# A change to a kernel

A Trainium2 kernel in raw Bass. Each change is traced through the code before it is run; then its result is given, and at the end why.

## The inputs

From the reference program:

~~~python
kernel_name = 'mk_hybrid_d1_jaxref_r4_7b079f'
~~~

The reference program's inputs, by name, type and shape:

~~~text
L0_attn_a_hidden_states: float32 [8, 1024, 256]
L0_attn_a_W_share: float32 [256, 16]
L0_attn_a_b_share: float32 [16]
L0_attn_a_Wq: float32 [256, 0]
L0_attn_a_bq: float32 [0]
L0_attn_a_Wk: float32 [256, 0]
L0_attn_a_bk: float32 [0]
L0_attn_a_Wv: float32 [256, 256]
L0_attn_a_bv: float32 [256]
L0_attn_a_Wo: float32 [256, 256]
L0_attn_a_bo: float32 [256]
L0_attn_b_W_kv: float32 [256, 64]
L0_attn_b_g_kv: float32 [64]
L0_attn_b_W_kdec: float32 [64, 256]
L0_attn_b_W_vdec: float32 [64, 256]
L0_attn_b_W_q: float32 [256, 128]
L0_attn_b_W_qdec: float32 [128, 256]
L0_attn_b_W_krope: float32 [256, 512]
L0_attn_b_W_qrope: float32 [128, 512]
L0_attn_b_W_o: float32 [256, 256]
L0_ffn_w_gate: float32 [704, 256]
L0_ffn_w_up: float32 [704, 256]
L0_ffn_w_down: float32 [256, 704]
~~~

## The kernel

This version passes the check below. Parts that the changes do not touch are left out, as marked.

~~~python
import numpy as np
from contextlib import ExitStack
import concourse.bass as bass
from concourse import mybir
from concourse.alu_op_type import AluOpType as ALU
F32 = mybir.dt.float32
F16 = mybir.dt.float16
BF16 = mybir.dt.bfloat16
I32 = mybir.dt.int32
ACT = mybir.ActivationFunctionType
AX = mybir.AxisListType
P = 128
NB, T, C = 8, 1024, 256
NT = T // P
KC = C // P
DS = 16
H, DH, DR = 16, 16, 32
G = 4
RKV, RQ = 64, 128
HID = 704
HH = HID // 2
# ... lines 22 to 32 left out
X_UP, W_UP = 2.0 ** 6, 2.0 ** 8
DOWN = 1.0 / (X_UP * W_UP)
M_CHUNKS = [(qt, c) for qt in range(NT) for c in range(qt // 4 + 1)]
E_CHUNKS = [(kt, c) for kt in range(NT) for c in range(kt // 4, 2)]
NCH = len(E_CHUNKS)
# ... lines 38 to 41 left out
T_UNITS = ([("M", i) for i in range(G * NCH)] + [("N", 0)] + [("E", i) for i in range(G * NCH)] +
           [("O", 0), ("O", 1)])
class Chain:
# ... lines 45 to 51 left out
    def step(self, ins):
        self.go(ins)
        self.wait()
def side_by_side(*programs):
# ... lines 56 to 61 stand in the diff
    for p in programs:
        for t in p:
# ... lines 64 to 80 stand in the diff
        t += 1.0
        if first and k in (1, 5):
            pair.append(t)
# ... lines 84 to 97 stand in the diff
    with ctx:
        def sb(name, shape, dt=F32):
            return ctx.enter_context(nc.sbuf_tensor(name, shape, dt))
        def sem(name):
            return ctx.enter_context(nc.semaphore(name))
        WGU = [sb(n, [P, KC, 2 * HID], F16) for n in ("WGU_hi", "WGU_lo")]
        WD = [sb(n, [P, 6, C], F16) for n in ("WD_hi", "WD_lo")]
        WSH = sb("WSH", [P, KC, P])
        WV = sb("WV", [P, KC, C])
        WO = sb("WO", [P, KC, C])
# ... lines 108 to 121 left out
        BSH = sb("BSH", [P, 1])
# ... lines 123 to 130 left out
        XU = sb("XU", [P, NT, C])
        XV = sb("XV", [P, NT, C])
        XN = sb("XN", [P, NT, C])
        XT2 = sb("XT2", [P, 2, KC * 256])
# ... lines 135 to 140 left out
        CLQ = sb("CLQ", [RKV, T], F16)
        CHK = sb("CHK", [RKV, T], F16)
# ... lines 143 to 151 left out
        RDA = sb("RDA", [P, NT])
# ... lines 153 to 155 left out
        BIG = sb("BIG", [P, 12288])
# ... lines 157 to 159 left out
        PT = BIG[:, 8192:12288].rearrange("p (b s t) -> p b s t", b=2, s=G)
        OTB = BIG[:, 8192:9216]
        RAWG, RAWD = BIG[:, 0:11 * C], BIG[:, 11 * C:11 * C + 2 * HID]
        SC = sb("SC", [P, 6920])
        SH = SC[:, 0:1024]
        MROW = SC[:, 1024:1536].bitcast(F16)
        VA = SC[:, 1536:1536 + NT * 257].rearrange("p (t n) -> p t n", t=NT)
        YA = SC[:, 3592:3848]
        XNF = XN[:, :, :].rearrange("p t n -> p (t n)")
        PA_AT = []
        for kt, c in E_CHUNKS:
# ... lines 171 to 173 left out
        def pa(n):
            kt = E_CHUNKS[n][0]
            at = sum(T - P * k for k in range(kt)) + PA_AT[n][0] - P * kt
            w = PA_AT[n][1] - PA_AT[n][0]
            return PA1[:, at:at + w] if kt < 2 else PA2[:, at - 1920:at - 1920 + w]
# ... lines 179 to 190 left out
        RT = SC[:, 0:2048].rearrange("p (b n) -> p b n", b=4)
        RHI = [SC[:, 3848 + 1024 * i:4360 + 1024 * i].bitcast(F16) for i in range(2)]
        RLO = [SC[:, 4360 + 1024 * i:4872 + 1024 * i].bitcast(F16) for i in range(2)]
        CHI = [SC[:, 5896:6408].bitcast(F16), CHK[:, :]]
        CLO = [CLQ[:, :], SC[:, 6408:6920].bitcast(F16)]
        PS = ctx.enter_context(nc.psum_tensor("PS", [P, 8, 512], F32))
        B5, B6, B7 = PS[:, 5, :], PS[:, 6, :], PS[:, 7, :]
# ... lines 198 to 201 left out
        def psem(name):
            phase_sems.append(sem(name))
            return phase_sems[-1]
# ... lines 205 to 209 left out
        vec_chain = psem("vec_chain")
# ... lines 211 to 217 left out
        xt_psum = psem("xt_psum")
        xt_ready = psem("xt_ready")
        sh_psum = psem("sh_psum")
        sh_ready = psem("sh_ready")
        va_psum = psem("va_psum")
        va_ready = psem("va_ready")
        ones_ready = psem("ones_ready")
        bias_added = psem("bias_added")
# ... lines 226 to 231 left out
        ae_done = psem("ae_done")
        acausal_done = psem("acausal_done")
        apv_psum = psem("apv_psum")
        ya_ready = psem("ya_ready")
        yt_psum = psem("yt_psum")
        yt_ready = psem("yt_ready")
        o_psum = psem("o_psum")
        o_added = psem("o_added")
# ... lines 240 to 248 left out
        d_psum = psem("d_psum")
        d_added = psem("d_added")
# ... lines 251 to 259 left out
        pj_psum = psem("pj_psum")
# ... lines 261 to 266 stand in the diff
        m_done = psem("m_done")
        nm_ready = psem("nm_ready")
        nm_psum = psem("nm_psum")
        mrow_ready = psem("mrow_ready")
        e_psum = psem("e_psum")
        e_done = psem("e_done")
# ... lines 273 to 284 left out
        def weight_tiles(n):
            src = PS[:, n % 2, 0:C]
            if n < 11:
                cols = slice(n * P, (n + 1) * P)
# ... lines 289 to 291 left out
        def spread(ap, nb):
# ... lines 293 to 304 stand in the diff
            return ("ff", args, ff_times(*args[1:])[1] * FF_UNIT)
# ... lines 306 to 314 left out
        def run_phase(eng, p, group, todo, library):
            if "begin" in library:
# ... lines 317 to 323 stand in the diff
                    side.append(library[name](*args, t0, stretch * (FF_UNIT if name == "ff" else 1.0), before))
                t0 += stretch * length
# ... lines 326 to 332 stand in the diff
            phase_end(eng, 0)
            run_phase(eng, 1, None, [ATT_A], library)
            run_phase(eng, 2, None, [feed_forward(XU, ALL, True)], library)
            run_phase(eng, 3, None, [LATENTS, project_group(0, False)], library)
            for n in range(4):
                run_phase(eng, 4 + n, n, tasks(n, False, True), library)
            with eng.Fori(1, NB - 1):
                for n in range(4):
                    run_phase(eng, 8 + n, n, tasks(n, True, True), library)
            for n in range(4):
                run_phase(eng, 12 + n, n, tasks(n, True, False), library)
            run_phase(eng, 16, None, [OUT_B, feed_forward(XV, ALL, True)], library)
        @block.sync
        def _(sp):
# ... lines 347 to 363 left out
            def extras():
                sp.dma_start(QX[32:96, :], CLQ[:, :]).then_inc(extras_in, 16)
                for s in range(G):
                    sp.dma_start(KX[32 + 16 * s:48 + 16 * s, s, :],
                                 CHK[16 * s:16 * s + 16, :]).then_inc(extras_in, 16)
# ... lines 369 to 380 stand in the diff
                                         part[side][16 * s:16 * s + 16, :]).then_inc(stacked, 16)
                            n += 1
                assert n == STACK_DMAS, n
                sp.wait_ge(stacked, 16 * STACK_DMAS)
# ... lines 385 to 440 left out
        def _(pool):
            po = nc.gpsimd
            def prologue():
# ... lines 444 to 456 left out
                for a in range(2):
                    ch.go(po.memset(VB[:, a, :, :, DH:DH + 1], 1.0))
# ... lines 459 to 470 stand in the diff
                                             pattern=[[0, G], [1, P]],
                                             channel_multiplier=-1).then_inc(causal_done, 1)
            def att_a(t0, k, before):
                yield t0 + 12 * k
                pool.wait_ge(xn_ready, NT)
                po.memset(VA[:, :, C:C + 1], 1.0).then_inc(ones_ready, 1)
                po.tensor_tensor(XU[:, :, :], XU[:, :, :], BO[:, :].unsqueeze(1).broadcast_to([P, NT, C]),
# ... lines 478 to 488 stand in the diff
                        yield t0 + k * t
                        pool.wait_ge(xq_ready, i + 1)
                        cols = slice(512 * i, 512 * i + 512)
                        for j in range(2):
                            po.tensor_tensor(blocks(XQP[:, j, cols]), blocks(XQ[:, cols]),
                                             spread(BMX[:, i % 2, 3 + j, :], 32), ALU.mult).then_inc(xq_parts, 1)
                    elif kind == "hpool":
                        yield t0 + k * t
                        pool.wait_ge(hq_ready, i + 1)
                        if i >= 2:
                            pool.wait_ge(ht_psum, i - 1)
                        for j in range(2):
# ... lines 501 to 507 stand in the diff
            tr = nc.tensor.transpose
            def prologue():
# ... lines 510 to 518 left out
                for half in range(2):
                    for k0, m in HCH:
                        pe.wait_ge(w_copied, n - 1)
                        for j in range(2):
                            at = j * HID + half * HH + k0
                            last = tr(PS[0:m, n % 2, j * P:(j + 1) * P], RAWD[:, at:at + m], IDF[:, :])
                        last.then_inc(w_psum, 1)
# ... lines 526 to 541 stand in the diff
                    if diagonal:
                        pe.wait_ge(causal_done, kt + 1)
                    else:
                        pe.wait_ge(e_done, G * (n + 1))
                    for s in range(G):
                        last = mm(PS[32 * s:32 * s + 32, 3 + c, q0 - 512 * c:512], VB[:, g % 2, kt, s, :],
# ... lines 548 to 559 stand in the diff
                        w = k1 - k0
                        last = mm(o[:, 0:w], q[:, s, qt * P:(qt + 1) * P], kk[:, s, k0:k1],
# ... lines 562 to 586 left out
            def transpose_pair(p):
                pe.wait_ge(xn_ready, 2 * p + 2)
                if p >= 1:
                    pe.wait_ge(xt_ready, p)
                for j in range(2):
                    for k in range(KC):
                        at = (2 * p + j) * C + k * P
                        last = tr(B7[:, k * 256 + j * P:k * 256 + (j + 1) * P], XNF[:, at:at + P], IDF[:, :])
                last.then_inc(xt_psum, 1)
            def out_rows(qt, src, w, bank):
                for k in range(KC):
                    last = tr(bank[:, k * P:(k + 1) * P], src[:, k * P:(k + 1) * P], IDF[:, :])
                last.then_inc(yt_psum, 1)
            def out_product(qt, w, bank):
                pe.wait_ge(yt_ready, qt + 1)
                for k in range(KC):
                    last = mm(bank[:, 256:512], YTS[:, qt % 2, k * P:(k + 1) * P], w[:, k, :],
# ... lines 604 to 630 stand in the diff
                        pe.wait_ge(va_ready, 4)
                    if i >= 2:
                        pe.wait_ge(am_done, i - 1)
                    k0, k1, diagonal = m_range(qt, c)
                    w = k1 - k0
                    last = mm(o[:, 0:w], SH[:, qt * P:(qt + 1) * P], SH[:, k0:k1], start=True, stop=not diagonal)
# ... lines 637 to 647 stand in the diff
                        pe.wait_ge(am_done, NCH)
                    if n >= 2:
                        pe.wait_ge(ae_done, n - 1)
# ... lines 651 to 677 stand in the diff
                        yield t0 + qt * k
                        if qt >= 3:
# ... lines 680 to 686 stand in the diff
                def take7():
                    if used7:
                        pe.wait_ge(*used7.pop())
                for t, kind, i in ff_times(tiles, first)[0]:
# ... lines 691 to 728 left out
                    else:
# ... lines 730 to 737 left out
                        last.then_inc(d_psum, 1)
                        used7.append((d_added, i + 1))
            def latents(t0, kf, before):
# ... lines 741 to 747 stand in the diff
                            last = mm(B5[:, t * RKV:(t + 1) * RKV], XTB[:, k, t * P:(t + 1) * P], WKV[:, k, :],
                                      start=(k == 0), stop=(k == KC - 1))
                last.then_inc(kv_psum, 1)
                for half in range(2):
# ... lines 752 to 754 left out
                    for k in range(KC):
                        last = mm(B6, WQ[:, k, :], XTB[:, k, 512 * half:512 * half + 512],
# ... lines 757 to 770 stand in the diff
                yield t0
# ... lines 772 to 775 left out
                for u in range(8):
                    yield t0 + (1 + 1.4 * u) * kf
                    side, c, rope = u // 4, (u % 4) // 2, u % 2 == 0
                    cols = slice(512 * c, 512 * c + 512)
                    if u == 0:
                        pe.wait_ge(vb_ready, 1)
                    if rope:
# ... lines 783 to 787 left out
                        else:
                            for w, o in ((WKR, B5), (WKX, B6)):
                                for k in range(KC):
# ... lines 791 to 797 stand in the diff
            def following(task):
                def run(*args):
                    steps, before = task(*args), args[-1]
# ... lines 801 to 804 left out
                    elif name == "ff":
                        pe.wait_ge(h_ready, 2 * len(of[1]))
                        pe.wait_ge(d_added, len(of[1]))
                    elif name == "latents":
                        pe.wait_ge(kvn_ready, 1)
                        pe.wait_ge(qc_ready, 2)
# ... lines 811 to 817 stand in the diff
                               "ff": following(ff), "latents": following(latents),
                               "project": following(project)}, prologue)
        @block.scalar
        def _(act):
            ac = nc.scalar
            def prologue():
                for n in range(17):
                    act.wait_ge(w_psum, n + 1)
# ... lines 826 to 840 stand in the diff
                        act.wait_ge(pv_done, NCH)
                        for c in range(2):
                            ac.activation(OTB[:, 512 * c:512 * c + 512], PS[:, 3 + c, :],
                                          ACT.Copy).then_inc(ot_ready, 1)
# ... lines 845 to 849 left out
            def copy_yt(qt, bank):
                act.wait_ge(yt_psum, qt + 1)
                if qt >= 2:
                    act.wait_ge(o_psum, qt - 1)
# ... lines 854 to 888 stand in the diff
                        act.wait_ge(xt_psum, i + 1)
                        ac.activation(XQP[:, :, 512 * i:512 * i + 512], B7H.rearrange("p (h n) -> p h n", h=2),
                                      ACT.Copy).then_inc(xt_ready, 1)
# ... lines 892 to 903 left out
            def latents(t0, k, before):
# ... lines 905 to 913 left out
                ac.activation(SQ, B5, ACT.Square).then_inc(sq_ready, 1)
                for half in range(2):
                    yield t0 + (12.5 + half) * k
# ... lines 917 to 923 stand in the diff
            def project(g, beside, t0, k, before):
                yield t0 + 0.5 * k
                act.wait_ge(vb_psum, 1)
                ac.activation(VB[:, g % 2, :, :, 0:DH], B5.rearrange("p (t s d) -> p t s d", s=G, d=DH),
                              ACT.Copy).then_inc(vb_ready, 1)
# ... lines 929 to 935 stand in the diff
                    else:
                        act.wait_ge(pj_psum, u + 1)
                        if beside:
                            act.wait_ge(extras_in, 16 * 5)
                        ac.activation(CHI[side][0:64, cols], B7[0:64, :], ACT.Copy).then_inc(hi_ready, 1)
# ... lines 941 to 943 left out
        def _(dve):
            ve = nc.vector
            chain = [None]
            def step(ins):
                chain[0].step(ins)
# ... lines 949 to 956 left out
            def moments(xb, t0, dt):
                for t in range(NT):
                    yield t0 + dt * t / 12
                    chain[0].go(ve.bn_stats(ST6[:, t, :], xb[:, t, :]))
                yield t0 + dt * 8 / 12
                chain[0].wait()
                for t in range(NT):
                    chain[0].go(ve.bn_aggr(MV[:, t, :], ST6[:, t, :]))
                chain[0].wait()
                yield t0 + dt * 10 / 12
                step(ve.tensor_scalar(S8[:, 0, :], MV[:, :, 1], EPS_LN, None, ALU.add))
                rsqrt(S8[:, 0, :], S8[:, 1, :], S8[:, 2, :])
                ve.scalar_tensor_tensor(S8[:, 3, :], MV[:, :, 0], -1.0, S8[:, 1, :], ALU.mult,
                                        ALU.mult).then_inc(moments_ready, 1)
# ... lines 971 to 990 left out
            def prologue():
# ... lines 992 to 1011 left out
                for n in range(17):
                    dve.wait_ge(w_high, n + 1)
# ... lines 1014 to 1022 stand in the diff
                        dve.wait_ge(m_psum, i + 1)
                        out = NM[:, s, qt:qt + 1] if c == 0 else NM2[:, s, qt - 4:qt - 3]
                        ve.tensor_reduce(out, o[:, 0:k1 - k0], AX.X, ALU.max, negate=True).then_inc(m_done, 1)
# ... lines 1026 to 1031 stand in the diff
                                         DELTA[:, :].unsqueeze(2).broadcast_to([32, NT, P]),
                                         ALU.mult).then_inc(mrow_ready, 1)
                    elif kind == "O":
# ... lines 1035 to 1040 left out
                        ve.tensor_tensor(AO[:, 4 * i:4 * i + 4, 64 * g:64 * g + 64].rearrange("p t (s d) -> p t s d", d=DH),
                                         o4[:, :, :, 0:DH], RD[:, i, :, :].unsqueeze(3).broadcast_to([P, 4, G, DH]),
                                         ALU.mult).then_inc(ao_ready, 1)
            def att_a(t0, k, before):
                if before:
                    yield t0
# ... lines 1047 to 1097 stand in the diff
                        dve.wait_ge(xn_ready, 2 * i + 2)
# ... lines 1099 to 1104 left out
                    elif kind == "h":
# ... lines 1106 to 1118 left out
                        for tt in gen:
# ... lines 1120 to 1166 stand in the diff
                                "latents": latents, "project": project}, prologue)
# ... lines 1168 to 1187 left out
    args = [nc.dram_tensor("in_" + n, a.shape, mybir.dt.from_np(a.dtype), kind="ExternalInput").ap()
            for n, a in arrays.items()]
# ... lines 1190 to 1193 left out
~~~

## The check

Each version is built for the chip and then run in the instruction-level simulator with its race detector on. The run must end, and the outputs must be finite and agree with the reference within bounds. A version can fail by a data race, a semaphore race, a deadlock, NaN or inf, wrong values, a read of memory that it has not written, or a refusal by the build. The simulator fills memory that was never written with NaN and refuses most reads of bytes that still belong to an earlier tile.

## Change 1, to the kernel above

~~~diff
--- before.py
+++ after.py
@@ -56,6 +56,7 @@
     heads = [[next(p, None), p] for p in programs]
     while any(h[0] is not None for h in heads):
         first = min((h for h in heads if h[0] is not None), key=lambda h: h[0])
+        yield first[0]
         first[0] = next(first[1], None)
 def one_after_another(*programs):
     last = 0.0
@@ -64,17 +65,18 @@
             assert t >= last - 1e-6, (p, t, last)
             last = t
             yield t
-T_STEP = 0.8
+T_LENGTH = {"M": 0.8, "N": 3.0, "E": 0.95, "O": 1.5}
+T_TIMES = [sum(T_LENGTH[kind] for kind, _ in T_UNITS[:u]) for u in range(len(T_UNITS) + 1)]
 FF_UNIT = 4.0
 def ff_times(tiles, first):
     ev, n = [], 2 * len(tiles)
     at = {}
     if first:
-        pair = [1.2, 2.2]
-        k0 = 3.6
-        ev += [(0.0, "moments", 0), (0.9, "norm", 0)]
+        pair = [1.7, 2.7]
+        k0 = 4.2
+        ev += [(0.0, "moments", 0), (1.15, "norm", 0)]
     else:
-        k0 = 0.4
+        k0 = 0.8
     t = k0
     for k in range(n):
         at[k] = t
@@ -84,14 +86,14 @@
             t += 1.0
     if first:
         for p in range(4):
-            ev += [(pair[p], "pair", p), (pair[p] + 0.9, "pairpool", p), (pair[p] + 1.2, "xt", p),
-                   (pair[p] + 1.3, "xtcopy", p)]
+            ev += [(pair[p], "pair", p), (pair[p] + 0.9, "pairpool", p), (pair[p] + 1.4, "xt", p),
+                   (pair[p] + 1.5, "xtcopy", p)]
     for k in range(n):
-        ev += [((at[k - 1] + 0.3) if k else k0 - 0.15, "gu", k), ((at[k - 1] + 0.35) if k else k0 - 0.1, "tanh", k),
-               (at[k], "h", k), (at[k] + 0.95, "hpool", k), (at[k] + 1.5, "ht", k), (at[k] + 1.55, "htcopy", k)]
+        ev += [(at[k] - 0.55, "gu", k), (at[k] - 0.3, "tanh", k), (at[k], "h", k), (at[k] + 0.95, "hpool", k),
+               (at[k] + 1.4, "ht", k), (at[k] + 1.5, "htcopy", k)]
         if k % 2:
-            ev += [(at[k] + 1.7, "down", k // 2), (at[k] + 1.95, "add", k // 2)]
-    return sorted(ev), t + 2.0
+            ev += [(at[k] + 1.75, "down", k // 2), (at[k] + 2.2, "add", k // 2)]
+    return sorted(ev), t + 1.4
 def build(nc, x, wsh, bsh, wv, bv, wo, bo, wkv, gkv, wkd, wvd, wq, wqd, wkr, wqr, wob, wg, wu, wd,
           cosT, sinT, delta8, sel4, y):
     ctx = ExitStack()
@@ -261,6 +263,7 @@
         rope_ready = psem("rope_ready")
         hi_ready = psem("hi_ready")
         lo_ready = psem("lo_ready")
+        rlo_ready = psem("rlo_ready")
         stacked = psem("stacked")
         extras_in = psem("extras_in")
         m_psum = psem("m_psum")
@@ -293,12 +296,10 @@
             return ap.unsqueeze(2).broadcast_to([P, nb, BLK])
         def blocks(ap):
             return ap.rearrange("p (b j) -> p b j", j=BLK)
-        def ring(u):
-            return PS[:, u % 3, :]
-        def t_times(t0=0.0):
-            return [t0 + T_STEP * u for u in range(len(T_UNITS))]
+        def ring(kind, i):
+            return PS[:, i % (5 if kind == "M" else 3), :]
         ALL, HALF1, HALF2 = tuple(range(8)), (0, 1, 2, 3), (4, 5, 6, 7)
-        OUT_B, LATENTS, ATT_A = ("out_b", (), 9.5), ("latents", (), 21.0), ("att_a", (), 57.0)
+        OUT_B, LATENTS, ATT_A = ("out_b", (), 10.5), ("latents", (), 24.0), ("att_a", (), 62.0)
         def project_group(g, beside=True):
             return ("project", (g, beside), 14.5)
         def feed_forward(*args):
@@ -317,7 +318,7 @@
                 library["begin"]()
             stretch = 1.0
             if group is not None and todo:
-                stretch = len(T_UNITS) * T_STEP / sum(length for _, _, length in todo)
+                stretch = T_TIMES[-1] / sum(length for _, _, length in todo)
             side, t0, before = [], 0.0, None
             for name, args, length in todo:
                 if name in library:
@@ -326,7 +327,8 @@
                 before = (name, args)
             main = [library["attend"](group, any(n == "out_b" for n, *_ in todo))] \
                 if group is not None and "attend" in library else []
-            side_by_side(*main, one_after_another(*side))
+            for _ in side_by_side(*main, one_after_another(*side)):
+                pass
             phase_end(eng, p)
         def whole_program(eng, library, prologue):
             prologue()
@@ -369,12 +371,13 @@
             def stack(g):
                 n = 0
                 for side, dst in ((0, QS[g % 2]), (1, KS[g % 2])):
-                    sp.wait_ge(lo_ready, 4 * (side + 1))
+                    sp.wait_ge(rlo_ready, 2 * (side + 1))
                     for j, part in enumerate((RHI, RHI, RLO) if side == 0 else (RHI, RLO, RHI)):
                         for s in range(G):
                             sp.dma_start(dst[32 * j:32 * j + 32, s, :],
                                          part[side][32 * s:32 * s + 32, :]).then_inc(stacked, 16)
                             n += 1
+                    sp.wait_ge(lo_ready, 2 * (side + 1))
                     for s in range(G):
                         for j, part in enumerate((CHI, CHI) if side == 0 else (CHI, CLO)):
                             sp.dma_start(dst[96 + 16 * j:112 + 16 * j, s, :],
@@ -459,12 +462,11 @@
                 ch.wait()
                 po.memset(NM2[:, :, :], 0.0).then_inc(consts, 1)
             def attend(g, _):
-                tt, n = t_times(), 0
                 for u, (kind, i) in enumerate(T_UNITS):
                     if kind == "E" and i % G == G - 1:
                         ch = i // G
                         if e_range(*E_CHUNKS[ch])[2]:
-                            yield tt[u] + 0.3
+                            yield T_TIMES[u] + 0.6
                             pool.wait_ge(e_done, i + 1)
                             blk = PT[:, ch % 2, :, 0:P]
                             po.affine_select(out=blk, in_=blk, compare_op=ALU.is_ge, fill=0.0, base=0,
@@ -478,11 +480,18 @@
                                  ALU.add).then_inc(bias_added, 1)
                 for n, (kt, c) in enumerate(E_CHUNKS):
                     if e_range(kt, c)[2]:
-                        yield t0 + (28.0 + 0.9 * n) * k
+                        yield t0 + (30.4 + 0.9 * n) * k
                         pool.wait_ge(ae_done, n + 1)
                         blk = pa(n)[:, 0:P]
                         po.affine_select(out=blk, in_=blk, compare_op=ALU.is_ge, fill=0.0, base=0,
                                          pattern=[[1, P]], channel_multiplier=-1).then_inc(acausal_done, 1)
+            def project(g, beside, t0, k, before):
+                for n in range(4):
+                    side, cols = n // 2, slice(512 * (n % 2), 512 * (n % 2) + 512)
+                    yield t0 + (2.8 * n + 3.8) * k
+                    pool.wait_ge(hi_ready, 2 * n + 1)
+                    po.tensor_tensor(RLO[side][:, cols], RT[:, 2 * (n % 2), :], RHI[side][:, cols],
+                                     ALU.subtract).then_inc(rlo_ready, 1)
             def ff(xb, tiles, first, t0, k, before):
                 for t, kind, i in ff_times(tiles, first)[0]:
                     if kind == "pairpool":
@@ -501,7 +510,7 @@
                             po.tensor_tensor(blocks(HQ[:, i % 2, j, 0:HH]), blocks(HV),
                                              spread(BMH[:, i % 2, 3 + j, :], HH // BLK),
                                              ALU.mult).then_inc(hq_parts, 1)
-            whole_program(pool, {"attend": attend, "att_a": att_a, "ff": ff}, prologue)
+            whole_program(pool, {"attend": attend, "att_a": att_a, "ff": ff, "project": project}, prologue)
         @block.tensor
         def _(pe):
             mm = nc.tensor.matmul
@@ -526,16 +535,11 @@
                         n += 1
             def attend(g, _):
                 q, kk = QS[g % 2], KS[g % 2]
-                def free(u):
-                    if u < 3:
-                        return
-                    kind, i = T_UNITS[u - 3]
-                    if kind == "M":
-                        pe.wait_ge(m_done, i + 1)
-                    elif kind == "E":
-                        pe.wait_ge(e_done, i + 1)
-                    elif kind == "N":
-                        pe.wait_ge(mrow_ready, 1)
+                def free(kind, i):
+                    if kind == "M" and i >= 5:
+                        pe.wait_ge(m_done, i - 4)
+                    elif kind == "E" and i >= 3:
+                        pe.wait_ge(e_done, i - 2)
                 def values(n):
                     kt, c = E_CHUNKS[n]
                     q0, q1, diagonal = e_range(kt, c)
@@ -548,12 +552,12 @@
                                   PT[:, n % 2, s, 0:q1 - q0], start=(kt == 0), stop=(kt == 4 * c + 3),
                                   tile_position=(0, 32 * s))
                     last.then_inc(pv_done, 1)
-                for u, (t, (kind, i)) in enumerate(zip(t_times(), T_UNITS)):
+                for t, (kind, i) in zip(T_TIMES, T_UNITS):
                     yield t
                     if kind == "O" and i == 0:
                         values(NCH - 1)
-                    free(u)
-                    o = ring(u)
+                    free(kind, i)
+                    o = ring(kind, i)
                     if kind == "M":
                         s, (qt, c) = i // NCH, M_CHUNKS[i % NCH]
                         k0, k1, diagonal = m_range(qt, c)
@@ -604,27 +608,56 @@
                               start=(k == 0), stop=(k == KC - 1))
                 last.then_inc(o_psum, 1)
             def att_a(t0, kf, before):
-                for p in range(4):
-                    yield t0 + (5 + 2 * p) * kf
-                    transpose_pair(p)
-                    yield t0 + (5.6 + 2 * p) * kf
-                    pe.wait_ge(xt_ready, p + 1)
-                    xt = XT2[:, p % 2, :]
-                    if p >= 1:
-                        pe.wait_ge(sh_ready, p)
-                    for k in range(KC):
-                        last = mm(B5[:, 0:256], WSH[:, k, :], xt[:, k * 256:(k + 1) * 256],
-                                  start=(k == 0), stop=(k == KC - 1))
-                    last.then_inc(sh_psum, 1)
-                    if p >= 1:
-                        pe.wait_ge(va_ready, p)
-                    for j in range(2):
+                def transposes():
+                    for p in range(4):
+                        yield t0 + (5 + 2 * p) * kf
+                        transpose_pair(p)
+                def products():
+                    for p in range(4):
+                        yield t0 + (7.4 + 2 * p) * kf
+                        pe.wait_ge(xt_ready, p + 1)
+                        xt = XT2[:, p % 2, :]
+                        if p >= 1:
+                            pe.wait_ge(sh_ready, p)
                         for k in range(KC):
-                            last = mm(B6[:, j * C:(j + 1) * C], xt[:, k * 256 + j * P:k * 256 + (j + 1) * P],
-                                      WV[:, k, :], start=(k == 0), stop=(k == KC - 1))
-                    last.then_inc(va_psum, 1)
+                            last = mm(B5[:, 0:256], WSH[:, k, :], xt[:, k * 256:(k + 1) * 256],
+                                      start=(k == 0), stop=(k == KC - 1))
+                        last.then_inc(sh_psum, 1)
+                        if p >= 1:
+                            pe.wait_ge(va_ready, p)
+                        for j in range(2):
+                            for k in range(KC):
+                                last = mm(B6[:, j * C:(j + 1) * C], xt[:, k * 256 + j * P:k * 256 + (j + 1) * P],
+                                          WV[:, k, :], start=(k == 0), stop=(k == KC - 1))
+                        last.then_inc(va_psum, 1)
+                def values():
+                    for qt in range(NT):
+                        yield t0 + (42 + 2 * qt) * kf
+                        o = PS[:, 5 + qt % 2, :]
+                        if qt == 0:
+                            pe.wait_ge(ae_done, NCH)
+                            pe.wait_ge(acausal_done, NT)
+                            pe.wait_ge(ones_ready, 1)
+                        if qt >= 2:
+                            pe.wait_ge(ya_ready, qt - 1)
+                        for kt in range(qt + 1):
+                            n = E_CHUNKS.index((kt, qt // 4))
+                            at = qt * P - PA_AT[n][0]
+                            last = mm(o[:, 0:C + 1], pa(n)[:, at:at + P], VA[:, kt, :],
+                                      start=(kt == 0), stop=(kt == qt))
+                        last.then_inc(apv_psum, 1)
+                def outputs():
+                    for qt in range(NT):
+                        yield t0 + (44.4 + 2 * qt) * kf
+                        pe.wait_ge(ya_ready, qt + 1)
+                        if qt >= 1:
+                            pe.wait_ge(o_added, qt)
+                        out_rows(qt, YA, WO, B7)
+                        yield t0 + (45.2 + 2 * qt) * kf
+                        out_product(qt, WO, B7)
+                yield from side_by_side(transposes(), products())
                 for i, (qt, c) in enumerate(M_CHUNKS):
-                    yield t0 + (14 + 0.9 * i) * kf
+                    yield t0 + (15.6 + 0.9 * i) * kf
                     o = PS[:, 5 + i % 2, :]
                     if i == 0:
                         pe.wait_ge(sh_ready, 4)
@@ -637,11 +670,11 @@
                     if diagonal:
                         last = mm(o[:, w - P:w], IDB[:, :], TRI[:, :], start=False, stop=True)
                     last.then_inc(am_psum, 1)
-                yield t0 + 25.5 * kf
+                yield t0 + 27.5 * kf
                 pe.wait_ge(anm_ready, 1)
                 tr(B7[0:8, 0:P], NMA[:, 0, :], IDF[:, :]).then_inc(anm_psum, 1)
                 for n, (kt, c) in enumerate(E_CHUNKS):
-                    yield t0 + (27.5 + 0.9 * n) * kf
+                    yield t0 + (29.5 + 0.9 * n) * kf
                     o = PS[:, 5 + n % 2, :]
                     if n == 0:
                         pe.wait_ge(amrow_ready, 1)
@@ -651,27 +684,7 @@
                     q0, q1, _ = e_range(kt, c)
                     mm(o[:, 0:q1 - q0], SH[:, kt * P:(kt + 1) * P], SH[:, q0:q1], start=True, stop=False)
                     mm(o[:, 0:q1 - q0], ONE8[:, :], MROW[:, q0:q1], start=False, stop=True).then_inc(ae_psum, 1)
-                for qt in range(NT):
-                    yield t0 + (40 + 2 * qt) * kf
-                    o = PS[:, 5 + qt % 2, :]
-                    if qt == 0:
-                        pe.wait_ge(ae_done, NCH)
-                        pe.wait_ge(acausal_done, NT)
-                        pe.wait_ge(ones_ready, 1)
-                    if qt >= 2:
-                        pe.wait_ge(ya_ready, qt - 1)
-                    for kt in range(qt + 1):
-                        n = E_CHUNKS.index((kt, qt // 4))
-                        at = qt * P - PA_AT[n][0]
-                        last = mm(o[:, 0:C + 1], pa(n)[:, at:at + P], VA[:, kt, :], start=(kt == 0), stop=(kt == qt))
-                    last.then_inc(apv_psum, 1)
-                    yield t0 + (41.1 + 2 * qt) * kf
-                    pe.wait_ge(ya_ready, qt + 1)
-                    if qt >= 1:
-                        pe.wait_ge(o_added, qt)
-                    out_rows(qt, YA, WO, B7)
-                    yield t0 + (41.5 + 2 * qt) * kf
-                    out_product(qt, WO, B7)
+                yield from side_by_side(values(), outputs())
             def out_b(t0, k, before):
                 for qt in range(NT + 1):
                     if qt < NT:
@@ -680,7 +693,7 @@
                             pe.wait_ge(o_added, qt - 2)
                         out_rows(qt, AO[:, qt, :], WOB, PS[:, 5 + qt % 3, :])
                     if qt >= 1:
-                        yield t0 + (qt + 0.1) * k
+                        yield t0 + (qt + 0.3) * k
                         out_product(qt - 1, WOB, PS[:, 5 + (qt - 1) % 3, :])
             def ff(xb, tiles, first, t0, kf, before):
                 used7 = []
@@ -741,7 +754,7 @@
                 for p in range(4):
                     yield t0 + (5 + 1.5 * p) * kf
                     transpose_pair(p)
-                    yield t0 + (5.7 + 1.5 * p) * kf
+                    yield t0 + (6.2 + 1.5 * p) * kf
                     pe.wait_ge(xt_ready, p + 1)
                     for t in (2 * p, 2 * p + 1):
                         for k in range(KC):
@@ -757,14 +770,14 @@
                                   start=(k == 0), stop=(k == KC - 1))
                     last.then_inc(qc_psum, 1)
                 for half in range(2):
-                    yield t0 + (18 + half) * kf
+                    yield t0 + (19 + 2 * half) * kf
                     pe.wait_ge(kvn_ready, 1)
                     if half:
                         pe.wait_ge(kvt_ready, 1)
                     for j in range(4):
                         last = tr(B7[0:RKV, j * P:(j + 1) * P], KVN[:, 4 * half + j, :], IDF[:, :])
                     last.then_inc(kvt_psum, 1)
-                yield t0 + 20 * kf
+                yield t0 + 23 * kf
                 pe.wait_ge(kvt_ready, 2)
                 pe.wait_ge(qc_ready, 2)
             def project(g, beside, t0, kf, before):
@@ -791,7 +804,7 @@
                                     last = mm(o, w[:, k, g, :], XTB[:, k, cols], start=(k == 0), stop=(k == KC - 1))
                     else:
                         if u >= 3:
-                            pe.wait_ge(lo_ready, u - 1)
+                            pe.wait_ge(lo_ready, u // 2)
                         w, latent = (WQD, QC) if side == 0 else (WKD, KVT)
                         last = mm(B7[0:64, :], w[:, 64 * g:64 * g + 64], latent[:, cols], start=True, stop=True)
                     last.then_inc(pj_psum, 1)
@@ -811,7 +824,7 @@
                         pe.wait_ge(kvt_ready, 2)
                     elif name == "project":
                         pe.wait_ge(rope_ready, 4)
-                        pe.wait_ge(lo_ready, 8)
+                        pe.wait_ge(lo_ready, 4)
                     yield from steps
                 return run
             whole_program(pe, {"attend": attend, "att_a": following(att_a), "out_b": following(out_b),
@@ -826,15 +839,15 @@
                     hi, lo, src = weight_tiles(n)
                     ac.activation(hi, src, ACT.Copy, scale=W_UP).then_inc(w_high, 1)
             def attend(g, _):
-                for u, (t, (kind, i)) in enumerate(zip(t_times(), T_UNITS)):
+                for t, (kind, i) in zip(T_TIMES, T_UNITS):
                     if kind == "E":
-                        yield t + 0.05
+                        yield t + 0.3
                         n, s = i // G, i % G
                         q0, q1, _ = e_range(*E_CHUNKS[n])
                         act.wait_ge(e_psum, i + 1)
                         if s == 0 and n >= 2:
                             act.wait_ge(pv_done, n - 1)
-                        ac.activation(PT[:, n % 2, s, 0:q1 - q0], ring(u)[:, 0:q1 - q0], ACT.Exp,
+                        ac.activation(PT[:, n % 2, s, 0:q1 - q0], ring(kind, i)[:, 0:q1 - q0], ACT.Exp,
                                       scale=SCALE_B).then_inc(e_done, 1)
                     elif kind == "O" and i == 0:
                         yield t + 0.05
@@ -854,35 +867,43 @@
                 ac.activation(YTS[:, qt % 2, :], bank[:, 0:C], ACT.Copy).then_inc(yt_ready, 1)
             def att_a(t0, k, before):
                 yield t0 + 4.5 * k
+                if before:
+                    act.wait_ge(rlo_ready, 4)
                 normalise(XU)
-                for p in range(4):
-                    yield t0 + (5.3 + 2 * p) * k
-                    act.wait_ge(xt_psum, p + 1)
-                    if p >= 2:
-                        act.wait_ge(va_psum, p - 1)
-                    ac.activation(XT2[:, p % 2, :], B7, ACT.Copy).then_inc(xt_ready, 1)
-                    yield t0 + (6.0 + 2 * p) * k
-                    act.wait_ge(sh_psum, p + 1)
-                    ac.activation(SH[:, 256 * p:256 * p + 256], B5[:, 0:256], ACT.Identity,
-                                  bias=BSH[:, 0:1]).then_inc(sh_ready, 1)
+                def transposed():
+                    for p in range(4):
+                        yield t0 + (5.6 + 2 * p) * k
+                        act.wait_ge(xt_psum, p + 1)
+                        if p >= 2:
+                            act.wait_ge(va_psum, p - 1)
+                        ac.activation(XT2[:, p % 2, :], B7, ACT.Copy).then_inc(xt_ready, 1)
+                def shared():
+                    for p in range(4):
+                        yield t0 + (8.2 + 2 * p) * k
+                        act.wait_ge(sh_psum, p + 1)
+                        ac.activation(SH[:, 256 * p:256 * p + 256], B5[:, 0:256], ACT.Identity,
+                                      bias=BSH[:, 0:1]).then_inc(sh_ready, 1)
+                yield from side_by_side(transposed(), shared())
                 for n, (kt, c) in enumerate(E_CHUNKS):
-                    yield t0 + (27.7 + 0.9 * n) * k
+                    yield t0 + (29.9 + 0.9 * n) * k
                     q0, q1, _ = e_range(kt, c)
                     act.wait_ge(ae_psum, n + 1)
                     if n == 0 and before:
                         act.wait_ge(stacked, 16 * STACK_DMAS)
                     ac.activation(pa(n), PS[:, 5 + n % 2, 0:q1 - q0], ACT.Exp, scale=SCALE_A).then_inc(ae_done, 1)
                 for qt in range(NT):
-                    yield t0 + (41.3 + 2 * qt) * k
+                    yield t0 + (44.6 + 2 * qt) * k
                     copy_yt(qt, B7)
             def out_b(t0, k, before):
                 for qt in range(NT):
-                    yield t0 + (qt + 0.05) * k
+                    yield t0 + (qt + 0.4) * k
                     copy_yt(qt, PS[:, 5 + qt % 3, :])
             def ff(xb, tiles, first, t0, k, before):
                 for t, kind, i in ff_times(tiles, first)[0]:
                     if kind == "norm":
                         yield t0 + k * t
+                        if before and before[0] == "project":
+                            act.wait_ge(rlo_ready, 4)
                         normalise(xb)
                     elif kind == "xtcopy":
                         yield t0 + k * t
@@ -917,7 +938,7 @@
                     act.wait_ge(qc_psum, half + 1)
                     ac.activation(QC[:, 512 * half:512 * half + 512], B6, ACT.Copy).then_inc(qc_ready, 1)
                 for half in range(2):
-                    yield t0 + (18.5 + half) * k
+                    yield t0 + (20 + 2 * half) * k
                     act.wait_ge(kvt_psum, half + 1)
                     ac.activation(KVT[0:RKV, 512 * half:512 * half + 512], B7[0:RKV, :],
                                   ACT.Copy, scale=GKV[0:RKV, 0:1]).then_inc(kvt_ready, 1)
@@ -929,7 +950,7 @@
                 for u in range(8):
                     side, c, rope = u // 4, (u % 4) // 2, u % 2 == 0
                     cols = slice(512 * c, 512 * c + 512)
-                    yield t0 + (1 + 1.4 * u + (1.3 if rope else 0.4)) * k
+                    yield t0 + (1 + 1.4 * u + (2.2 if rope else 1.2)) * k
                     if rope:
                         act.wait_ge(rope_ready, u // 2 + 1)
                         ac.activation(RHI[side][:, cols], RT[:, 2 * (u // 2 % 2), :], ACT.Copy).then_inc(hi_ready, 1)
@@ -1014,9 +1035,9 @@
                     hi, lo, src = weight_tiles(n)
                     ve.scalar_tensor_tensor(lo, src, W_UP, hi, ALU.mult, ALU.subtract).then_inc(w_copied, 1)
             def attend(g, after_out):
-                for u, (t, (kind, i)) in enumerate(zip(t_times(), T_UNITS)):
-                    o = ring(u)
-                    yield t + 0.05
+                for t, (kind, i) in zip(T_TIMES, T_UNITS):
+                    o = ring(kind, i)
+                    yield t + (0.2 if kind == "M" else 0.5)
                     if kind == "M":
                         s, (qt, c) = i // NCH, M_CHUNKS[i % NCH]
                         k0, k1, _ = m_range(qt, c)
@@ -1026,6 +1047,7 @@
                     elif kind == "N":
                         dve.wait_ge(m_done, G * NCH)
                         ve.tensor_tensor(NM[:, :, 4:8], NM[:, :, 4:8], NM2[:, :, :], ALU.min).then_inc(nm_ready, 1)
+                        yield t + 1.2
                         dve.wait_ge(nm_psum, 1)
                         ve.tensor_tensor(QX[0:32, :].rearrange("p (j n) -> p j n", j=NT),
                                          o[0:32, 0:P].unsqueeze(1).broadcast_to([32, NT, P]),
@@ -1047,51 +1069,64 @@
                     dve.wait_ge(loaded, 16)
                 yield from moments(XU, t0, 4 * k)
                 for p in range(4):
-                    yield t0 + (6.5 + 2 * p) * k
+                    yield t0 + (8.4 + 2 * p) * k
                     dve.wait_ge(va_psum, p + 1)
                     ve.tensor_tensor(VA[:, 2 * p:2 * p + 2, 0:C], B6.rearrange("p (t n) -> p t n", t=2),
                                      BV[:, :].unsqueeze(1).broadcast_to([P, 2, C]), ALU.add).then_inc(va_ready, 1)
                 for i, (qt, c) in enumerate(M_CHUNKS):
-                    yield t0 + (14.3 + 0.9 * i) * k
+                    yield t0 + (16.0 + 0.9 * i) * k
                     dve.wait_ge(am_psum, i + 1)
                     k0, k1, _ = m_range(qt, c)
                     ve.tensor_reduce(NMA[:, c, qt:qt + 1], PS[:, 5 + i % 2, 0:k1 - k0], AX.X, ALU.max,
                                      negate=True).then_inc(am_done, 1)
-                yield t0 + 25.3 * k
+                yield t0 + 27 * k
                 dve.wait_ge(am_done, NCH)
                 ve.tensor_tensor(NMA[:, 0, 4:8], NMA[:, 0, 4:8], NMA[:, 1, 4:8], ALU.min).then_inc(anm_ready, 1)
-                yield t0 + 26 * k
+                yield t0 + 28.3 * k
                 dve.wait_ge(anm_psum, 1)
                 step(ve.memset(MROW, 0.0))
                 ve.tensor_tensor(MROW[0:8, :].rearrange("p (j n) -> p j n", j=NT),
                                  B7[0:8, 0:P].unsqueeze(1).broadcast_to([8, NT, P]),
                                  DELTA[0:8, :].unsqueeze(2).broadcast_to([8, NT, P]),
                                  ALU.mult).then_inc(amrow_ready, 1)
-                for qt in range(NT):
-                    yield t0 + (40.8 + 2 * qt) * k
-                    o = PS[:, 5 + qt % 2, :]
-                    dve.wait_ge(apv_psum, qt + 1)
-                    step(ve.reciprocal(RDA[:, qt:qt + 1], o[:, C:C + 1]))
-                    if qt >= 1:
-                        dve.wait_ge(yt_psum, qt)
-                    ve.tensor_scalar(YA, o[:, 0:C], RDA[:, qt:qt + 1], None, ALU.mult).then_inc(ya_ready, 1)
-                    yield t0 + (41.8 + 2 * qt) * k
-                    dve.wait_ge(o_psum, qt + 1)
-                    if qt == 0:
-                        dve.wait_ge(bias_added, 1)
-                    ve.tensor_tensor(XU[:, qt, :], XU[:, qt, :], B7[:, 256:512], ALU.add).then_inc(o_added, 1)
+                def normalised():
+                    for qt in range(NT):
+                        yield t0 + (43.3 + 2 * qt) * k
+                        o = PS[:, 5 + qt % 2, :]
+                        dve.wait_ge(apv_psum, qt + 1)
+                        step(ve.reciprocal(RDA[:, qt:qt + 1], o[:, C:C + 1]))
+                        if qt >= 1:
+                            dve.wait_ge(yt_psum, qt)
+                        ve.tensor_scalar(YA, o[:, 0:C], RDA[:, qt:qt + 1], None, ALU.mult).then_inc(ya_ready, 1)
+                def added():
+                    for qt in range(NT):
+                        yield t0 + (46 + 2 * qt) * k
+                        dve.wait_ge(o_psum, qt + 1)
+                        if qt == 0:
+                            dve.wait_ge(bias_added, 1)
+                        ve.tensor_tensor(XU[:, qt, :], XU[:, qt, :], B7[:, 256:512], ALU.add).then_inc(o_added, 1)
+                yield from side_by_side(normalised(), added())
             def out_b(t0, k, before):
                 for qt in range(NT):
-                    yield t0 + (qt + 1.2) * k
+                    yield t0 + (qt + 1.8) * k
                     dve.wait_ge(o_psum, qt + 1)
                     ve.tensor_tensor(XV[:, qt, :], XV[:, qt, :], PS[:, 5 + qt % 3, 256:512], ALU.add)\
                       .then_inc(o_added, 1)
-            def ff(xb, tiles, first, t0, k, before):
+            def ff(*args):
+                return side_by_side(ff_chains(*args), ff_adds(*args))
+            def ff_adds(xb, tiles, first, t0, k, before):
+                for t, kind, i in ff_times(tiles, first)[0]:
+                    if kind == "add":
+                        yield t0 + k * t
+                        dve.wait_ge(d_psum, i + 1)
+                        ve.scalar_tensor_tensor(xb[:, tiles[i], :], B7[:, 0:C], DOWN, xb[:, tiles[i], :],
+                                                ALU.mult, ALU.add).then_inc(d_added, 1)
+            def ff_chains(xb, tiles, first, t0, k, before):
                 for t, kind, i in ff_times(tiles, first)[0]:
                     if kind == "moments":
                         if xb is XV:
                             dve.wait_ge(o_added, NT)
-                        yield from moments(xb, t0 + k * t, 0.85 * k)
+                        yield from moments(xb, t0 + k * t, 1.0 * k)
                     elif kind == "pair":
                         cols = slice(512 * i, 512 * i + 512)
                         yield t0 + k * t
@@ -1120,47 +1155,39 @@
                             yield tt
                             if tt > t0 + k * (t + 0.26 + 0.7 * 0.8) and i >= 1:
                                 dve.wait_ge(hq_parts, 2 * i)
-                    elif kind == "add":
-                        yield t0 + k * t
-                        dve.wait_ge(d_psum, i + 1)
-                        ve.scalar_tensor_tensor(xb[:, tiles[i], :], B7[:, 0:C], DOWN, xb[:, tiles[i], :],
-                                                ALU.mult, ALU.add).then_inc(d_added, 1)
             def latents(t0, k, before):
                 yield from moments(XU, t0, 4 * k)
-                yield t0 + 13.5 * k
+                yield t0 + 14.5 * k
                 dve.wait_ge(sq_ready, 1)
                 step(ve.tensor_reduce(S8[:, 4, :], SQ.rearrange("p (t n) -> p t n", t=NT), AX.X, ALU.add))
-                yield t0 + 14.5 * k
+                yield t0 + 15.5 * k
                 step(ve.tensor_scalar(S8[:, 4, :], S8[:, 4, :], 1.0 / RKV, EPS_RMS, ALU.mult, ALU.add))
                 rsqrt(S8[:, 4, :], S8[:, 5, :], S8[:, 6, :])
                 ve.tensor_tensor(KVN, B5.rearrange("p (t n) -> p t n", t=NT),
                                  S8[:, 5, :].unsqueeze(2).broadcast_to([P, NT, RKV]), ALU.mult).then_inc(kvn_ready, 1)
             def project(g, beside, t0, k, before):
-                for u in range(9):
-                    if u < 8 and u % 2 == 0:
-                        c = (u % 4) // 2
+                def ropes():
+                    for n in range(4):
+                        c = n % 2
                         cols = slice(512 * c, 512 * c + 512)
-                        a, b2 = RT[:, 2 * (u // 2 % 2), :], RT[:, 2 * (u // 2 % 2) + 1, :]
-                        yield t0 + (1 + 1.4 * u + 0.3) * k
-                        dve.wait_ge(pj_psum, u + 1)
-                        if u >= 4:
-                            dve.wait_ge(lo_ready, u - 3)
+                        a, b2 = RT[:, 2 * (n % 2), :], RT[:, 2 * (n % 2) + 1, :]
+                        yield t0 + (2.8 * n + 1.8) * k
+                        dve.wait_ge(pj_psum, 2 * n + 1)
+                        if n >= 2:
+                            dve.wait_ge(rlo_ready, n - 1)
                         chain[0].go(ve.tensor_tensor(a, B5, COS[:, cols], ALU.mult))
-                        yield t0 + (1 + 1.4 * u + 0.6) * k
+                        yield t0 + (2.8 * n + 2.2) * k
                         step(ve.tensor_tensor(b2, B6, SIN[:, cols], ALU.mult))
-                        yield t0 + (1 + 1.4 * u + 0.9) * k
+                        yield t0 + (2.8 * n + 2.6) * k
                         ve.tensor_tensor(a, a, b2, ALU.add).then_inc(rope_ready, 1)
-                    if u >= 1:
-                        v = u - 1
-                        side, c, rope = v // 4, (v % 4) // 2, v % 2 == 0
-                        cols = slice(512 * c, 512 * c + 512)
-                        yield t0 + (1 + 1.4 * v + (1.8 if rope else 2.35)) * k
-                        dve.wait_ge(hi_ready, v + 1)
-                        if rope:
-                            full, hi, lo = RT[:, 2 * (v // 2 % 2), :], RHI[side][:, cols], RLO[side][:, cols]
-                        else:
-                            full, hi, lo = B7[0:64, :], CHI[side][0:64, cols], CLO[side][0:64, cols]
-                        ve.tensor_tensor(lo, full, hi, ALU.subtract).then_inc(lo_ready, 1)
+                def content_low():
+                    for n in range(4):
+                        side, cols = n // 2, slice(512 * (n % 2), 512 * (n % 2) + 512)
+                        yield t0 + (2.8 * n + 4.3) * k
+                        dve.wait_ge(hi_ready, 2 * n + 2)
+                        ve.tensor_tensor(CLO[side][0:64, cols], B7[0:64, :], CHI[side][0:64, cols],
+                                         ALU.subtract).then_inc(lo_ready, 1)
+                yield from side_by_side(ropes(), content_low())
             def begin():
                 chain[0] = Chain(dve, vec_chain)
             whole_program(dve, {"begin": begin, "attend": attend, "att_a": att_a, "out_b": out_b, "ff": ff,
~~~

### Trace

1. The hunks in order.
   - `side_by_side` becomes a generator that yields each head's time.
   - `T_STEP` becomes `T_LENGTH`/`T_TIMES`, and the `ff_times` offsets move.
   - New semaphore `rlo_ready`.
   - `ring` uses PSUM banks 0-4 for M and banks 0-2 otherwise. Phase lengths grow.
   - SP `stack` waits `rlo_ready`, then `lo_ready`.
   - GpSimd takes over the RLO subtraction.
   - PE `free` is rewritten. `att_a` splits into transposes/products and values/outputs; `out_b` and `latents` move in time. `project` waits `lo_ready` at `u // 2`, and `following` at 4.
   - ScalarE gets `rlo_ready` waits before `normalise`, and `att_a` is split.
   - VectorE gets split N, `att_a`, `ff` and `project`.

2. Does the generator form still execute everything? `run_phase` drains it with `for _ in ...: pass`, and the inner uses are `yield from` or a returned generator. The yielded value is the minimum head, taken before that head advances, so times are non-decreasing when each program's are. The assertion `t >= last - 1e-6` then holds for the new pairs: 43.3, 45.3, 46, 47.3 on VectorE; 42, 44, 44.4, 45.2, 46 on PE. Closed.

3. Are the M banks safe? E_CHUNKS has 8 + 4 = 12 entries, so M has 48 units. M0-4 take banks 0-4, and M5 takes bank 0 after `m_done` 1. M47 takes bank 2 after `m_done` 43, whose unit M42 used bank 2. Banks 3 and 4 also hold the PV sums. In this group the first `values` follows E work, which follows N, and `nm_ready` comes after VectorE's `wait_ge(m_done, G * NCH)`. The previous group's PV sums were copied by ScalarE into OTB before PE could use them in O, and a phase end lies between. No overlap found.

4. N, E and O banks. N writes bank 0 after `nm_ready`, so all M reads are over. E3 waits `e_done` 1 and reuses bank 0; E47 waits `e_done` 45 and reuses bank 2. `free` does nothing for O: does O0 in bank 0 meet E45's exponent read? `values(NCH - 1)` precedes it. Chunk 11 is kt=7, diagonal, so PE waits `causal_done` 8, and GpSimd issued that after `e_done` 48. Both O banks are free.

5. The old `free` made E2 wait `mrow_ready` for bank 0; now E0 takes bank 0, which VectorE reads for QX. E0's product needs QX, so its wait should precede it, but the E lines 562-586 are left out. Nothing printed shows an early write.

6. `project` by hand. n=0: VectorE writes RT[0], RT[1] and signals `rope_ready` 1. ScalarE writes RHI and signals `hi_ready` 1. GpSimd waits 2*0+1=1, subtracts, `rlo_ready` 1. Content: ScalarE `hi_ready` 2, VectorE waits 2, `lo_ready` 1. n=2 rewrites RT[0] after `rlo_ready` 1; n=3 rewrites RT[2] after 2. PE u=3 rewrites B7 after `lo_ready` 1, u=5 after 2, u=7 after 3, each being exactly the preceding content read. Every semaphore has one producer engine here. GpSimd operands are all SBUF, which the Trainium skill's PSUM page requires.

7. Does `stack` read too early? Side 0 waits `rlo_ready` 2: both RLO halves, and through them both RHI halves. It waits `lo_ready` 2 before CHI and CLO. Side 1 waits 4 and 4. The end totals are 4 each, matching `following`.

8. RT shares SC with SH and VA. With GpSimd as the last RT reader, what stops `att_a` from overwriting it? ScalarE waits `rlo_ready` 4 before `normalise(XU)`; transposes, SH and VA all descend from `xn_ready`. `pa` writes wait all stack DMAs. For `ff` the same wait stands in the norm branch only; a non-first `ff` directly after `project` would lack it, but the task lists and the feed-forward buffers are left out, so no overlap is shown.

9. `att_a` pairs. PE order T0 5, T1 7, P0 7.4, T2 9, P1 9.4. T1 waits `xt_ready` 1 (ScalarE 5.6). ScalarE's copy 2 at 9.6 waits `va_psum` 1 from P0. P1 waits `sh_ready` 1 (8.2) and `va_ready` 1 (8.4). Later, V2 waits `ya_ready` 1, so bank 5 has been read. N1 at 45.3 waits `yt_psum` 1 (44.4) before rewriting YA. O1 at 46.4 waits `o_added` 1 (46.0). O7 at 58.4 waits `o_added` 7 (58.0). B7's right half is rewritten only after `yt_ready`. No cycle.

10. `out_b`: rows at qt, copy qt+0.4, product qt+1.3, add qt+1.8; rows 3 waits `o_added` 1 at 1.8. `ff`: gu -0.55, tanh -0.3, h 0, ht +1.4, copy +1.5, down +1.75, add +2.2; the next B7 user waits `d_added`. The add now sits in its own program, so it does not queue behind an inner h chain. Producers precede consumers.

11. One inversion: if PE waits `nm_ready` at N's time T, VectorE signals at T+0.5 (formerly T+0.05). A deadlock needs a VectorE side step inside that half unit that depends on a PE side step also inside it. Direct gaps are 0.8 for project, 0.5 for `out_b`, 1.8 for down/add (0.45 times 4) and 0.4 for the `att_a` maxima, each times a stretch that the left-out task lists set. Before the stretch, only the maxima could fit, in a 0.1-wide slot. Not demonstrated.

12. Nested VectorE chains: `content_low` and `ff_adds` do not touch `vec_chain`, and the add into RT follows `step`, which waits for both products. Read-after-write stays guarded, as the Trainium skill's VectorE page demands.

13. Weighing: the riskiest new access is GpSimd's late read of RT beside its reuse as SH and VA; `act.wait_ge(rlo_ready, 4)` closes it for `att_a`. What remains is the N window and unseen lines, neither showing a fault. The forecast is a pass.

Verdict before the run: it passes the check (chance of passing: 77 in 100).

### Result

The version failed with a data race.

~~~text
RaceCondition: Single-core race (core 0)
READ(XU) without proper synchronization with prior op WRITE(XU) which is DVE instruction #1091, but this READ is only synchronized with DVE instructions through #1090.
Prior Instruction I-15210 : DVE TensorScalarPtr wait:S[d_psum]>=4 out=[dt.float32@XU_set+1792:[[2048, 128], [1, 256]]] in=[dt.float32@PS_set+3584:[[4096, 128], [1, 256]], 0.00006103515625, dt.float32@XU_set+1792:[[2048, 128], [1, 256]]] op0=AluOpType.mult reverse0=False op1=AluOpType.add reverse1=False apply_transpose=False is_tensor_scalar_addr=False is_scalar_tensor_tensor=True is_tensor_tensor_scan=False negate_second_output=False  update:S[d_added]++1
Current Instruction I-15218 : DVE BNStats out=[dt.float32@ST6_set+42:[[48, 128], [1, 6]]] in=[dt.float32@XU_set+1792:[[2048, 128], [1, 256]]]  update:S[vec_chain]++1
~~~

## Trying a fix

The message names two VectorE instructions: I-15210, #1091, adds into `XU` tile 7 (offset 1792 = 7 * 256) after `d_psum` 4, and I-15218 takes BNStats of that tile into `ST6` offset 42 = 7 * 6. So the add is `i` = 3 of a half feed-forward, and the reader is the following task's `moments(XU, ...)`, likely in `latents`. The seven numbers between fit tiles 0-6. Nothing there makes VectorE wait for #1091. PE waits for `d_added` in `following`, but only behind the first yield of its `latents`, at `5 * kf`, too late for this read; only an `attend` step that happens to stand between could order the two here. The moved add (+2.2) and shorter tail (`t + 1.4`) shrink the printed gap from 1.05 to 0.2 ff units, and likely none does. Here `latents` can wait for its predecessor's `d_added` itself, so that the order does not hang on the interleaving. `ff` already waits for `o_added` on XV.

~~~diff
--- before.py
+++ after.py
@@ -1157,4 +1157,7 @@
                                 dve.wait_ge(hq_parts, 2 * i)
             def latents(t0, k, before):
+                if before and before[0] == "ff":
+                    yield t0
+                    dve.wait_ge(d_added, len(before[1][1]))
                 yield from moments(XU, t0, 4 * k)
                 yield t0 + 14.5 * k
~~~

VectorE now waits for all four adds before its first BNStats in `latents`, whatever the interleaving. The adds stand earlier in its own stream, so the wait adds no cycle; the count matches PE's wait in `following`. `before` is None in phase 3. What weighs against a pass is a second fault hidden behind this one, in the `attend` timing or another task boundary whose lines are left out. Chance of passing: 73 in 100.

The patched version passed the check.

The pass bears out that a missing wait on `d_added` was the fault, including the guess from left-out task lists that `latents` is the reader; the patched version was not run on a chip. The patch cures it and undoes nothing. One printed place leaves the same question open: `att_a` adds into XU on VectorE, and `ff_chains` waits for `o_added` only `if xb is XV` before its `moments`. The passing run reported no race there, but the lines that would show whether such an `ff` on XU follows `att_a` within one phase, and what orders it, are left out.

## Why change 1 failed

The rule, from the message, is that a read needs synchronization even with an earlier write of its own engine. Before the change, the N unit's wait on `nm_psum` likely carried it; VectorE's `attend` has no E branch to do so. The Trainium skill's VectorE page calls such a read unsafe, but measured that one intervening VectorE op removes the staleness: with seven between, a chip would likely be unharmed.

The trace in hindsight. The forecast was wrong. Step 10 checked the add's timing and stopped at "the next B7 user waits `d_added`". That guards the PSUM bank through PE and says nothing of who next reads XU on VectorE. Step 12 then declared that "Read-after-write stays guarded" after looking only at `project` and at the absence of `vec_chain` in `ff_adds`. After the list in step 1, no step visited VectorE's `latents`, whose unchanged first line reads XU. Step 13 then named the reuse of RT as the riskiest access and said that what remained showed no fault, which was false for this read of XU.

The printed code showed the missing wait, though the task lists that place `latents` among the units are left out. `ff_adds` ends with `.then_inc(d_added, 1)` and no wait, `latents` opened with `moments(XU, ...)`, and `moments` issues its `bn_stats` before any `chain[0].wait()`. The patched version puts the wait in front of them.

Step 8 examined waits across a task boundary for RT but did not extend that question to XU.

To carry over. When a change retimes interleaved tasks, check at each task boundary that every read by the next task is ordered after the last write of its buffer by a wait or an explicit drain, direct or through other engines' semaphores, same-engine writes included. A path through interleaved steps counts only where those steps still stand between the write and the read.
